# A change to a kernel

A Trainium2 kernel in raw Bass. Each change is traced through the code before it is run; then its result is given, and at the end why.

## The kernel

This version passes the check below. Parts that the changes do not touch are left out, as marked.

~~~python
import concourse.bass as bass
from concourse import mybir
from contextlib import ExitStack
def attention_moe_block(nc, x_in, wq_in, wk_in, wv_in, wo_in, gate_in, w13_in, w2_in,
                        sup_in, sdown_in, cos_in, sin_in, out):
    fp32 = mybir.dt.float32
    f32r = mybir.dt.float32r
    i32 = mybir.dt.int32
    u32 = mybir.dt.uint32
    ALU = mybir.AluOpType
    ACT = mybir.ActivationFunctionType
    X_AXIS = mybir.AxisListType.X
    P = 128
    TOK, C = x_in.shape
    KC = C // P
    NB = 2
    T = TOK // NB
    NT = TOK // P
    TB = T // P
    HD = 16
# ... lines 21 to 23 left out
    QC = 512
    NQC = T // QC
    TQ = QC // P
# ... lines 27 to 30 left out
    E = gate_in.shape[1] - 1
    TOPK = 4
    F2 = w13_in.shape[2] // KC
    F = F2 // 2
    FH = F // 2
    W13 = KC * F2
    WE = W13 + 2 * C
    BLK = P // 2
# ... lines 39 to 50 stand in the diff
    STEPS = HALVES // 2
    NSB, NPB, LAG = 3, 6, 2
# ... lines 53 to 59 stand in the diff
    with ctx:
        def keep(name, shape, dt=fp32):
            return ctx.enter_context(nc.sbuf_tensor(name, shape, dt))
        def sem(name):
            return ctx.enter_context(nc.semaphore(name))
        def sb(scope, name, shape, dt=fp32):
            return scope.enter_context(nc.sbuf_tensor(name, shape, dt))
        def ps(scope, name, cols):
            return scope.enter_context(nc.psum_tensor(name, [P, cols], fp32))
        xres = keep("xres", [P, NT, C])
        ident = keep("ident", [P, P])
        tri = keep("tri", [P, P], f32r)
        ones = keep("ones", [P, P], f32r)
        iota_e = keep("iota_e", [P, E])
# ... lines 74 to 79 stand in the diff
        lg = keep("lg", [P, NT, E + 1])
        top = keep("top", [P, NT, TOPK])
        chosen = keep("chosen", [P, NT, TOPK])
        rank = keep("rank", [P, NT, TOPK])
        rows = keep("rows", [P, NT, ROW])
        x2T = keep("x2T", [P, KC, TOK])
# ... lines 86 to 88 left out
        wqkv = sb(sa, "wqkv", [P, KC, C + 2 * KVC])
        wo_h = sb(sa, "wo_h", [P, KC, C], f32r)
        wo_l = sb(sa, "wo_l", [P, KC, C], f32r)
# ... lines 92 to 97 left out
        wo = sb(sa1, "wo", [P, KC, C])
# ... lines 99 to 115 left out
        probs = sb(sa2, "probs", [P, NPB, 2 * QC])
        enr = sb(sa2, "enr", [P, 2, QC])
# ... lines 118 to 129 left out
        hot = sb(sa2, "hot", [P, TQ, TOPK, E])
        mask = sb(sa2, "mask", [P, TQ, E], f32r)
        mask_sum = sb(sa2, "mask_sum", [P, E])
        hr = sb(sa2, "hr", [P, TQ, TOPK, E])
# ... lines 134 to 136 left out
        ring = sb(sm, "ring", [P, RING * WE])
        hot_base = sb(sm, "hot_base", [P, 2, TOPK, E])
        ex = sb(sm, "ex", [P, NT, E + 1])
        den = sb(sm, "den", [P, NT, 2])
        top4 = sb(sm, "top4", [P, NT, TOPK])
        sgate = sb(sm, "sgate", [P, NT])
        cnt = sb(sm, "cnt", [P, 8, E])
        cnt_i = sb(sm, "cnt_i", [P, 4, E], i32)
# ... lines 145 to 147 left out
        expert_of = sb(sm, "expert_of", [P, NTILE])
        expert_i = sb(sm, "expert_i", [1, 2, NTILE], i32)
        slot_f = sb(sm, "slot_f", [P, NT, TOPK])
        slot = sb(sm, "slot", [P, NT * TOPK], i32)
        sm5 = ExitStack()
        sup_h = sb(sm5, "sup_h", [P, KC, 2 * FS], f32r)
        sup_l = sb(sm5, "sup_l", [P, KC, 2 * FS], f32r)
        sdown_h = sb(sm5, "sdown_h", [P, NFS, C], f32r)
        sdown_l = sb(sm5, "sdown_l", [P, NFS, C], f32r)
        x2h = sb(sm5, "x2h", [P, KC, QC], f32r)
        x2l = sb(sm5, "x2l", [P, KC, QC], f32r)
        sg = sb(sm5, "sg", [P, 2, QC])
        sh = sb(sm5, "sh", [P, 3, QC])
        sm4 = ExitStack()
        sup = sb(sm4, "sup", [P, KC, 2 * FS])
        sdown = sb(sm4, "sdown", [P, NFS, C])
        sm4.close()
        shT_h = sb(sm5, "shT_h", [P, NFS, QC], f32r)
        shT_l = sb(sm5, "shT_l", [P, NFS, QC], f32r)
        sm5.close()
        sm6 = ExitStack()
# ... lines 169 to 185 stand in the diff
        p_xT = [ps(sp1, f"p_xT{i}", 512) for i in range(2)]
        p_qkv = [ps(sp1, f"p_qkv{i}", 512) for i in range(2)]
        p_st = [ps(sp1, f"p_st{i}", 4 * P) for i in range(3)]
        sp1.close()
        sp2 = ExitStack()
        p_s = [ps(sp2, f"p_s{i}", 2 * QC) for i in range(NSB)]
        p_o = ps(sp2, "p_o", QC)
        bench = ps(sp2, "bench", QC)
        sp2.close()
        sp5 = ExitStack()
        p_g = [ps(sp5, f"p_g{i}", QC) for i in range(2)]
        p_u = [ps(sp5, f"p_u{i}", QC) for i in range(2)]
# ... lines 198 to 202 left out
        p_xs = [ps(sp6, f"p_xs{i}", 512) for i in range(2)]
        p_gu = [ps(sp6, f"p_gu{i}", 512) for i in range(2)]
        p_hT = [ps(sp6, f"p_hT{i}", 512) for i in range(2)]
        p_y = [ps(sp6, f"p_y{i}", 512) for i in range(2)]
# ... lines 207 to 213 left out
        const_step = sem("const_step")
        init_ready = sem("init_ready")
        sorted_init = sem("sorted_init")
# ... lines 217 to 267 left out
        scattered = sem("scattered")
# ... lines 269 to 281 left out
        weights_slot = [sem(f"weights_slot{s}") for s in range(RING)]
        weights_arrived = sem("weights_arrived")
        w13_placed = sem("w13_placed")
        w2_placed = sem("w2_placed")
        xs_loaded = [sem(f"xs_loaded{s}") for s in range(NXS // LG)]
        xsT_in_psum = sem("xsT_in_psum")
        xsT_ready = sem("xsT_ready")
        gu_in_psum = sem("gu_in_psum")
        silu_ready = sem("silu_ready")
        h_ready = sem("h_ready")
# ... lines 292 to 300 stand in the diff
        out_stored = sem("out_stored")
        ROUNDS = NQC * NKV
        USTEPS = NQC * STEPS
        chain = [("encT", 0), ("encT", 1), ("proj", 0), ("proj", 1), ("x2T", 0), ("x2T", 1), ("route", 0), ("rank", 0)]
        behind = [0, 1, 2, 3, 10, 11, 15, 19]
        jobs = {u: [] for u in range(USTEPS + LAG + 2)}
        for r in range(ROUNDS):
            jobs[(r + 1) * TB + LAG].append(("turn", r, 0))
# ... lines 309 to 317 left out
        def block_cols(f):
            return slice(f * P, min(FS, (f + 1) * P))
        FS_LAST = FS - (NFS - 1) * P
        ENGINES = 4
        def stage_end(eng, n):
            eng.drain().then_inc(stage_done, 1)
            wait_apart(eng, stage_done, n * ENGINES)
        def wait_apart(eng, semaphore, count):
            if not isinstance(count, int):
# ... lines 327 to 334 stand in the diff
            sp.dma_start(xres[:, 0:TB, :], x_tiles[:, 0:TB, :]).then_inc(x_loaded, 16)
            sp.dma_start(wqkv[:, :, 0:C], wq_in.rearrange("(k p) n -> p k n", p=P)).then_inc(small_loaded, 16)
            sp.dma_start(wqkv[:, :, C:QK], wk_in.rearrange("(k p) n -> p k n", p=P)).then_inc(small_loaded, 16)
            sp.dma_start(wqkv[:, :, QK:], wv_in.rearrange("(k p) n -> p k n", p=P)).then_inc(small_loaded, 16)
            sp.dma_start(cos[:, :, :], cos_in).then_inc(small_loaded, 16)
            sp.dma_start(sin[:, :, :], sin_in).then_inc(small_loaded, 16)
            sp.dma_start(wo[:, :, :], wo_in.rearrange("(k p) n -> p k n", p=P)).then_inc(small_loaded, 16)
            sp.dma_start(gw[:, :, :], gate_in.rearrange("(k p) n -> p k n", p=P)).then_inc(small_loaded, 16)
            sp.dma_start(xres[:, TB:NT, :], x_tiles[:, TB:NT, :]).then_inc(x_loaded, 16)
# ... lines 344 to 352 stand in the diff
                sp.dma_start(ring[0:FH, s * WE + W13:(s + 1) * WE],
                             w2_in[bass.ds(e, 1), :, :].rearrange("a p n -> p (a n)")).then_inc(weights_slot[s], 16)
            def relay(e, s):
                sp.wait_ge(weights_slot[s], (e // RING + 1) * 32 if isinstance(e, int) else (e // RING + 1) * 32)
                sp.sem_inc(weights_arrived, 1)
            sp.wait_ge(stage_done, 2 * NB * ENGINES)
            both = "(k p) (two f) -> p k two f"
            to, frm = sup[:, :, :].rearrange("p k (two f) -> p k two f", two=2), sup_in.rearrange(both, p=P, two=2)
            for cols, loaded in ((slice(0, 2 * P), sup_first_loaded), (slice(2 * P, FS), sup_loaded)):
                for k in range(KC):
                    sp.dma_start(to[:, k, :, cols], frm[:, k, :, cols]).then_inc(loaded, 16)
            last = FS - (NFS - 1) * P
            sp.dma_start(sdown[:, 0:NFS - 1, :],
                         sdown_in[0:(NFS - 1) * P, :].rearrange("(k p) n -> p k n", p=P)).then_inc(sdown_loaded, 16)
            sp.dma_start(sdown[0:last, NFS - 1, :], sdown_in[(NFS - 1) * P:FS, :]).then_inc(sdown_loaded, 16)
            for e in range(RING):
                load_expert(e, e)
            for e in range(RING - RELAY):
                relay(e, e)
            sp.wait_ge(tables_ready, 1)
            def refill(e, s):
                free_at = sp.value_load(cnt_i[0:1, 3, bass.ds(e - RING, 1)], min_val=1, max_val=NTILE + 1)
                sp.wait_ge(tiles_done, free_at)
                load_expert(e, s)
                r = e - RELAY
                sp.wait_ge(weights_slot[(s - RELAY) % RING], ((r - (s - RELAY) % RING) // RING + 1) * 32
                           if isinstance(e, int) else rounds(r, (s - RELAY) % RING))
                sp.sem_inc(weights_arrived, 1)
            NR = (E - RING) // RING
            with sp.Fori(0, NR, 1) as j:
                for s in range(RING):
                    def rounds(r, slot_, j=j, s=s):
                        return (j + (2 if s >= RELAY else 1)) * 32
                    refill(j * RING + RING + s, s)
            for e in range(RING * (NR + 1), E):
# ... lines 388 to 399 stand in the diff
            for c in range(NT // TQ):
                sp.wait_ge(out_ready, c + 1)
                if c + NFIN < NT // TQ:
                    load_sums(c + NFIN)
                sp.dma_start(out_tiles[:, c * TQ:(c + 1) * TQ, :], xres[:, c * TQ:(c + 1) * TQ, :])\
                  .then_inc(out_stored, 16)
            sp.wait_ge(out_stored, 16 * (NT // TQ))
        @block.gpsimd
        def _(pool):
            g = nc.gpsimd
# ... lines 410 to 417 stand in the diff
            g.memset(eps[:, 0:1], 1e-5)
            g.memset(eps[:, 1:2], 1e-6)
            g.memset(macc[:, 0, :].bitcast(fp32), 0.0)
# ... lines 421 to 439 stand in the diff
                    n = b * TB + i + 1
                    if i >= 2:
                        pool.wait_ge(stack_in_psum, 3 * (n - 2))
                    wait_apart(pool, roped, n)
                    k_src = qkr[:, i % 2, C:QK].rearrange("p (h o d) -> p h o d", o=1, d=HD)\
                        .to_broadcast([P, NKV, SLOTS, HD])
# ... lines 446 to 451 left out
                for qc in range(NQC):
                    tile = b * TB + qc * TQ
                    wait_apart(pool, xn2_ready, tile + TQ)
                    nc.gpsimd.tensor_copy(rows[:, bass.ds(tile, TQ), 0:C], xn2[:, :, :]).then_inc(rows_copied, 1)
                    wait_apart(pool, xt2_ready, 2 * (2 * b + qc) + 2)
                    nc.gpsimd.tensor_copy(x2T[:, :, bass.ds(tile * P, QC)].rearrange("p k (q t) -> p q k t", t=P),
# ... lines 458 to 464 stand in the diff
                for k in range(TOPK):
                    pool.indirect_dma_start(
# ... lines 467 to 491 stand in the diff
                return nc.scalar.activation(o, i_, ACT.Copy, **kw)
            def project_out(b, i):
                act.wait_ge(qkv_in_psum, b * TB + i + 1)
                pq = p_qkv[i % 2]
                nc.scalar.activation(sq_junk[:, 0:C], pq[:, 0:C], ACT.Square, scale=float(C) ** -0.5,
                                     accum_out=msq[:, i, 0:1]).then_inc(squares, 1)
                nc.scalar.activation(sq_junk[:, C:QK], pq[:, C:QK], ACT.Square, scale=float(KVC) ** -0.5,
                                     accum_out=msq[:, i, 1:2]).then_inc(squares, 1)
                copy(vext[:, i, :, 0:HD], pq[:, QK:QK + KVC].rearrange("p (h d) -> p h d", d=HD))
                copy(raw[:, i, :], pq[:, 0:QK]).then_inc(raw_ready, 1)
# ... lines 502 to 504 left out
            copy(wo_h[:, :, :], wo[:, :, :]).then_inc(wo_high, 1)
            with act.Fori(0, NB, 1) as b:
                for i in range(TB):
# ... lines 508 to 511 left out
                    copy(xnT[:, i % 2, :], p_xT[i % 2][:, 0:C]).then_inc(xT_ready, 1)
# ... lines 513 to 515 left out
                for i in range(TB):
                    for part in range(3):
                        act.wait_ge(stack_in_psum, b * 3 * TB + 3 * i + part + 1)
                        pst = p_st[part][:, :].rearrange("p (h t) -> p h t", t=P)
                        cols = slice(i * P, (i + 1) * P)
                        if part < 2:
                            last = copy(qst[:, 4 * part:4 * part + 4, cols], pst)
                        else:
                            copy(kst[0:64, 0, :, cols], pst[0:64])
                            last = copy(kst[64:128, 1, :, cols], pst[64:128])
                        last.then_inc(stack_ready, 1)
                stage_end(act, b * 2 + 1)
                for j in range(2 * USTEPS):
# ... lines 529 to 531 left out
                    nc.scalar.activation(probs[:, j % NPB, :], p_s[j % NSB][:, :], ACT.Exp,
                                         scale=float(HD) ** -0.5).then_inc(probs_ready, 1)
                stage_end(act, b * 2 + 2)
            def x2_high_part(c):
                if not isinstance(c, int) or c > 0:
                    act.wait_ge(sgu_in_psum, c * NFS)
                copy(x2h[:, :, :], x2T[:, :, bass.ds(c * QC, QC)]).then_inc(x2_high, 1)
            def shared_silu(c, f):
# ... lines 540 to 544 left out
                nc.scalar.activation(sg[0:pf, f % 2, :], p_g[f % 2][0:pf, :], ACT.Silu).then_inc(ssilu_ready, 1)
            def h_high_part(c, f):
                pf = min(P, FS - f * P)
                act.wait_ge(sh_ready, c * NFS + f + 1)
                if isinstance(c, int) and c == f == 0:
                    act.wait_ge(sup_split, NFS)
                    act.wait_ge(sdown_split, 1)
                if f == 0 and (not isinstance(c, int) or c > 0):
                    act.wait_ge(sdown_in_psum, c * TQ)
                copy(shT_h[0:pf, f, :], sh[0:pf, f % 3, :]).then_inc(h_high, 1)
            def shared_chunk(c, last_one):
# ... lines 556 to 560 left out
                if not last_one:
# ... lines 562 to 566 left out
            act.wait_ge(sup_first_loaded, 16 * KC)
            for f in range(NFS):
                if f == 2:
                    act.wait_ge(sup_loaded, 16 * KC)
                blk = block_cols(f)
                copy(two(sup_h)[:, :, :, blk], two(sup)[:, :, :, blk]).then_inc(sup_high, 1)
            act.wait_ge(sdown_loaded, 32)
            copy(sdown_h[:, 0:NFS - 1, :], sdown[:, 0:NFS - 1, :])
            copy(sdown_h[0:FS_LAST, NFS - 1, :], sdown[0:FS_LAST, NFS - 1, :]).then_inc(sdown_high, 1)
            shared_chunk(0, False)
            with act.Fori(1, NT // TQ - 1, 1) as c:
# ... lines 578 to 643 stand in the diff
            dve.wait_ge(consts_ready, 1)
            dve.wait_ge(x_loaded, 32)
            dve.wait_ge(small_loaded, 16 * 7)
            def rsqrt(value, y, t, eps_, step):
                step(v.tensor_scalar(value, value, eps_, None, ALU.add))
                step(v.tensor_single_scalar(y.bitcast(i32), value.bitcast(i32), 1, ALU.logical_shift_right))
                step(v.tensor_scalar(y.bitcast(i32), y.bitcast(i32), -1.0, float(0x5f3759df), ALU.mult, ALU.add))
                for _ in range(3):
                    step(v.tensor_tensor(t, y, y, ALU.mult))
                    step(v.scalar_tensor_tensor(out=t, in0=t, scalar=-0.5, in1=value, op0=ALU.mult, op1=ALU.mult))
                    step(v.scalar_tensor_tensor(out=y, in0=t, scalar=1.5, in1=y, op0=ALU.add, op1=ALU.mult))
# ... lines 655 to 658 left out
            with dve.Fori(0, NB, 1) as b:
# ... lines 660 to 664 left out
                for i in range(TB):
                    last = v.bn_stats(st[:, i, :], xres[:, bass.ds(b * TB + i, 1), :].rearrange("p a c -> p (a c)"))
# ... lines 667 to 674 left out
                for i in range(TB):
                    v.tensor_scalar(xn[:, i, :], xres[:, bass.ds(b * TB + i, 1), :].rearrange("p a c -> p (a c)"),
                                    mv[:, i, 0:1], rstd[:, i:i + 1], ALU.subtract, ALU.mult).then_inc(xn_ready, 1)
                for i in range(TB):
# ... lines 679 to 705 left out
                    v.tensor_tensor(qkr[:, d, :], rc_t[:, :], rs_t[:, :], ALU.add).then_inc(roped, 1)
# ... lines 707 to 718 left out
                def on_bench(kind, qc, h):
# ... lines 720 to 722 left out
                    if kind == "turn":
# ... lines 724 to 730 left out
                        v.tensor_tensor(enc[:, qc // NKV, :, r * G * HD:(r + 1) * G * HD]
                                        .rearrange("p t (g e) -> p t g e", e=HD), turned[:, :, :, 0:HD],
                                        rsum[:, qc % 2, :, :].unsqueeze(3).to_broadcast([P, TQ, G, HD]),
                                        ALU.mult).then_inc(bench_read, 1)
# ... lines 735 to 774 left out
                    elif kind == "route":
# ... lines 776 to 797 left out
                        with nc.allow_low_precision(reason="sums of at most 4 ones are exact"):
                            v.tensor_reduce(mask[:, :, :], hot[:, :, :, :].rearrange("p t k e -> p t e k"), X_AXIS,
                                            ALU.add).then_inc(mask_ready, 1)
                    elif kind == "rank":
                        v.tensor_tensor(hr[:, :, :, :], hot[:, :, :, :],
                                        bank[:, 0:TQ * E].rearrange("p (t o e) -> p t o e", o=1, t=TQ)
                                        .to_broadcast([P, TQ, TOPK, E]), ALU.mult).then_inc(bench_read, 1)
# ... lines 805 to 810 left out
                        v.tensor_reduce(rank[:, four, :], hr[:, :, :, :], X_AXIS, ALU.add).then_inc(rank_ready, 1)
# ... lines 812 to 874 left out
            def x2_low_part(c):
                dve.wait_ge(x2_high, c + 1)
                part = x2T[:, :, bass.ds(c * QC, QC)]
# ... lines 878 to 903 left out
            def shared_sums(c):
                for q in range(TQ):
# ... lines 906 to 908 left out
                    v.scalar_tensor_tensor(out=xt, in0=p_d[q % 2][:, 0:C], scalar=sgate[:, one], in1=xt,
                                           op0=ALU.mult, op1=ALU.add).then_inc(shared_added, 1)
            def shared_chunk(c, last_one):
# ... lines 912 to 916 left out
                if not last_one:
# ... lines 918 to 937 left out
            for h in range(2):
                half = slice(h * BLK, (h + 1) * BLK)
                v.tensor_copy(expert_of[half, :], p_eid[half, h * P:h * P + NTILE])
            v.tensor_copy(expert_i[:, :, :], p_eid[0:1, 0:2 * P].rearrange("p (h t) -> p h t", h=2)[:, :, 0:NTILE])\
                .then_inc(tables_ready, 1)
            shared_sums(0)
            with dve.Fori(1, NT // TQ - 1, 1) as c:
# ... lines 945 to 1000 stand in the diff
            tr = nc.tensor.transpose
            def project(b, i):
                n = b * TB + i + 1
                pe.wait_ge(xT_ready, n)
                if i >= 2:
                    pe.wait_ge(raw_ready, n - 2)
                for k in range(KC):
                    last = mm(p_qkv[i % 2][:, 0:C + 2 * KVC], xnT[:, i % 2, k * P:(k + 1) * P], wqkv[:, k, :],
                              start=(k == 0), stop=(k == KC - 1))
# ... lines 1010 to 1012 left out
            with pe.Fori(0, NB, 1) as b:
                for i in range(TB):
# ... lines 1015 to 1019 left out
                    for k in range(KC):
                        last = tr(p_xT[d][:, k * P:(k + 1) * P], xn[:, i, k * P:(k + 1) * P], ident[:, :])
# ... lines 1022 to 1025 left out
                for i in range(TB):
                    n = b * TB + i + 1
                    for part in range(3):
                        if part == 0:
                            pe.wait_ge(q_split, n)
                        if part == 2:
                            pe.wait_ge(k_split, n)
                        if i >= 1:
                            pe.wait_ge(stack_ready, b * 3 * TB + 3 * (i - 1) + part + 1)
                        for h in range(4):
                            src = (qsplit[:, i % 2, 2 * (4 * part + h):2 * (4 * part + h) + 2, :, :]
                                   .rearrange("p h s e -> p (h s e)") if part < 2 else
# ... lines 1038 to 1060 left out
                def on_bench(kind, qc, h):
# ... lines 1062 to 1086 left out
                    elif kind == "proj":
                        for q in range(2):
                            for k in range(KC):
                                at = slice(q * C + k * P, q * C + (k + 1) * P)
# ... lines 1091 to 1094 left out
                    elif kind == "route":
                        for t in range(TQ):
                            for k in range(KC):
                                at = t % 2 * C + k * P
                                last = mm(bank[:, t * (E + 1):(t + 1) * (E + 1)], xt2[:, t // 2, at:at + P],
                                          gw[:, k, :], start=(k == 0), stop=(k == KC - 1))
                    else:
                        for t in range(TQ):
                            at = t * E
# ... lines 1104 to 1120 left out
            mm(p_tot[:, 0:E], ones[:, :], macc[:, 0, :], start=True, stop=True).then_inc(totals_in_psum, 1)
            def shared_gate_up(c, f):
# ... lines 1123 to 1128 left out
                for o, dst in ((0, p_g), (FS, p_u)):
                    for k in range(KC):
# ... lines 1131 to 1133 left out
                        mm(dst[f % 2][0:pf, :], high, x_high, start=(k == 0), stop=False)
                        mm(dst[f % 2][0:pf, :], high, x_low, start=False, stop=False)
                        last = mm(dst[f % 2][0:pf, :], low, x_high, start=False, stop=(k == KC - 1))
                last.then_inc(sgu_in_psum, 1)
            def shared_down(c):
                def part(q, f):
# ... lines 1140 to 1142 left out
                    mm(p_d[q % 2][:, 0:C], h_high_, high, start=(f == 0), stop=False)
                    mm(p_d[q % 2][:, 0:C], h_high_, low, start=False, stop=False)
                    return mm(p_d[q % 2][:, 0:C], h_low_, high, start=False, stop=(f == NFS - 1))
                pe.wait_ge(h_split, c * NFS + NFS - 1)
                for q in range(2):
                    for f in range(NFS - 1):
                        part(q, f)
                pe.wait_ge(h_split, c * NFS + NFS)
                for q in range(2):
                    part(q, NFS - 1).then_inc(sdown_in_psum, 1)
                for q in range(2, TQ):
                    pe.wait_ge(shared_added, c * TQ + q - 1)
                    for f in range(NFS):
                        last = part(q, f)
# ... lines 1157 to 1163 left out
            for h in range(2):
                last = mm(p_eid[:, h * P:(h + 1) * P], eid_b[:, h, :], ident[:, :], start=True, stop=True)
            last.then_inc(eid_in_psum, 1)
            shared_down(0)
            with pe.Fori(1, NT // TQ, 1) as c:
                for f in range(NFS):
# ... lines 1170 to 1238 stand in the diff
    C, P = 256, 128
    E, F2, _ = a["ffn_w13"].shape
    F = a["ffn_w2"].shape[2]
    x = a["attn_x"].reshape(-1, C)
    w13 = a["ffn_w13"].transpose(0, 2, 1).reshape(E, C // P, P, F2).transpose(0, 2, 1, 3).reshape(E, P, -1)
    w2 = a["ffn_w2"].transpose(0, 2, 1).reshape(E, 2, F // 2, C).transpose(0, 2, 1, 3).reshape(E, F // 2, -1)
    HD, T = 16, a["attn_x"].shape[1]
# ... lines 1246 to 1272 left out
~~~

## The check

Each version is built for the chip and then run in the instruction-level simulator with its race detector on. The run must end, and the outputs must be finite and agree with the reference within bounds. A version can fail by a data race, a semaphore race, a deadlock, NaN or inf, wrong values, a read of memory that it has not written, or a refusal by the build. The simulator fills memory that was never written with NaN and refuses most reads of bytes that still belong to an earlier tile.

## Change 1, to the kernel above

~~~diff
--- before.py
+++ after.py
@@ -39,12 +39,14 @@
     NTILE = ((TOK * TOPK + (BLK - 1) * (E - 1)) // BLK + 1 + 1) // 2
     RING = 8
     RELAY = 2
-    ROW = C + 1 + 2 * TOPK
-    R_ID, R_W, R_E = C, C + 1, C + 1 + TOPK
-    NACC = 3
+    ROW = C + 1 + 3 * TOPK
+    R_PAD, R_TO, R_W, R_E = C, C + 1, C + 1 + TOPK, C + 1 + 2 * TOPK
+    PLACES = TOK + P
     NXS = 12
-    NFIN = 3
+    NYS = 6
+    NFIN = 2
     LG = 4
+    NGRP = (NTILE + LG - 1) // LG
     FS = sup_in.shape[1] // 2
     NFS = (FS + P - 1) // P
     HALVES = 2 * NKV * (T // P)
@@ -53,7 +55,8 @@
     def dram(name, shape, dt):
         return nc.dram_tensor(name, shape, dt, kind="Internal").ap()
     sorted_rows = dram("sorted_rows", (NTILE * P, ROW), fp32)
-    acc = [dram(f"token_sum{a}", (TOK + P, C), fp32) for a in range(NACC)]
+    expert_out = dram("expert_out", (TOPK * PLACES, C), fp32)
+    from_choice = expert_out.rearrange("(k r) c -> k r c", k=TOPK)
     x_tiles = x_in.rearrange("(t p) c -> p t c", p=P)
     out_tiles = out.rearrange("(t p) c -> p t c", p=P)
     ctx = ExitStack()
@@ -74,6 +77,8 @@
         eps = keep("eps", [P, 2])
         init_row = keep("init_row", [P, ROW])
         token_id = keep("token_id", [P, NT], i32)
+        places = keep("places", [P, NT, TOPK], i32)
+        pad_id = keep("pad_id", [P, 1], i32)
         iota_i = keep("iota_i", [P, E], i32)
         gw = keep("gw", [P, KC, E + 1])
         macc = keep("macc", [P, 2, E], f32r)
@@ -169,17 +174,18 @@
         sm7 = ExitStack()
         placed = sb(sm7, "placed", [P, 4, 2, WE])
         sm7.close()
-        fin = sb(sm6, "fin", [P, NACC, NFIN, TQ, C])
-        rest = sb(sm6, "rest", [P, 4 * 2 * WE - NACC * NFIN * TQ * C])
+        fin = sb(sm6, "fin", [P, TOPK, NFIN, TQ, C])
+        rest = sb(sm6, "rest", [P, 4 * 2 * WE - TOPK * NFIN * TQ * C])
         xs = sb(sm6, "xs", [P, NXS, ROW])
-        second_id = sb(sm6, "second_id", [BLK, NXS, 2])
         xsT = sb(sm6, "xsT", [P, 2, C])
         hg = sb(sm6, "hg", [P, 2, F])
         hh = sb(sm6, "hh", [P, 2, F])
         hT = sb(sm6, "hT", [FH, 2, 2 * P])
-        cw4 = sb(sm6, "cw4", [P, NXS, TOPK])
-        cw = sb(sm6, "cw", [P, NXS])
-        ys = sb(sm6, "ys", [P, NXS, C])
+        mine = sb(sm6, "mine", [P, 2, LG, TOPK])
+        picks = sb(sm6, "picks", [P, 2, LG, 2, TOPK])
+        cw = sb(sm6, "cw", [P, NTILE, 2])
+        goes_to = sb(sm6, "goes_to", [P, NTILE], i32)
+        ys = sb(sm6, "ys", [P, NYS, C])
         sm6.close()
         sm.close()
         sp1 = ExitStack()
@@ -292,9 +298,12 @@
         hT_in_psum = sem("hT_in_psum")
         hT_ready = sem("hT_ready")
         tiles_done = sem("tiles_done")
+        mine_found = sem("mine_found")
+        picks_made = sem("picks_made")
         cw_ready = sem("cw_ready")
+        goes_to_ready = sem("goes_to_ready")
         y_ready = sem("y_ready")
-        y_added = [sem(f"y_added{a}") for a in range(NACC)]
+        y_out = [sem(f"y_out{s}") for s in range(NYS)]
         acc_loaded = [sem(f"acc_loaded{c}") for c in range(NT // TQ)]
         acc_summed = sem("acc_summed")
         out_ready = sem("out_ready")
@@ -327,8 +336,6 @@
                 count = eng.to_reg(count)
                 eng.wait_ge(consts_ready, 1)
             eng.wait_ge(semaphore, count)
-        def adds_before(g, d, h):
-            return g * (2 * NXS // NACC) + (2 * d + h) // NACC
         block = ctx.enter_context(nc.Block())
         @block.sync
         def _(sp):
@@ -344,9 +351,6 @@
             sp.wait_ge(init_ready, 1)
             sp.dma_start(sorted_rows.rearrange("(t p) c -> p t c", p=P),
                          init_row[:, :].unsqueeze(1).to_broadcast([P, NTILE, ROW])).then_inc(sorted_init, 16)
-            for a in range(NACC):
-                sp.dma_start(acc[a].rearrange("(t p) c -> p t c", p=P),
-                             init_row[:, 0:C].unsqueeze(1).to_broadcast([P, TOK // P + 1, C])).then_inc(sorted_init, 16)
             def load_expert(e, s):
                 sp.dma_start(ring[:, s * WE:s * WE + W13],
                              w13_in[bass.ds(e, 1), :, :].rearrange("a p n -> p (a n)")).then_inc(weights_slot[s], 16)
@@ -388,12 +392,12 @@
                 refill(e, e % RING)
             for e in range(E - RELAY, E):
                 relay(e, e % RING)
-            for a in range(NACC):
-                sp.wait_ge(y_added[a], 16 * ((2 * NTILE - a + NACC - 1) // NACC))
+            for s in range(NYS):
+                sp.wait_ge(y_out[s], 16 * ((NTILE - s + NYS - 1) // NYS))
             def load_sums(c):
-                for a in range(NACC):
-                    sp.dma_start(fin[:, a, c % NFIN, :, :],
-                                 acc[a][c * QC:(c + 1) * QC, :].rearrange("(t p) c -> p t c", p=P))\
+                for k in range(TOPK):
+                    sp.dma_start(fin[:, k, c % NFIN, :, :],
+                                 from_choice[k, c * QC:(c + 1) * QC, :].rearrange("(t p) c -> p t c", p=P))\
                       .then_inc(acc_loaded[c], 16)
             for c in range(NFIN):
                 load_sums(c)
@@ -410,8 +414,9 @@
             g.memset(init_row[:, 0:R_E], 0.0)
             g.memset(init_row[:, R_E:ROW], -1.0).then_inc(const_step, 1)
             pool.wait_ge(const_step, 1)
-            g.iota(init_row[:, R_ID:R_ID + 1].bitcast(i32), [[0, 1]], base=TOK, channel_multiplier=1)\
-                .then_inc(init_ready, 1)
+            g.iota(pad_id[:, :], [[0, 1]], base=TOK, channel_multiplier=1).then_inc(const_step, 1)
+            pool.wait_ge(const_step, 2)
+            g.tensor_copy(init_row[:, R_PAD:R_PAD + 1], pad_id[:, :]).then_inc(init_ready, 1)
             g.memset(ident[:, :], 0.0)
             g.memset(tri_whole[:, :], 1.0)
             g.memset(ones[:, :].bitcast(fp32), 1.0)
@@ -421,19 +426,21 @@
             g.memset(vext[:, :, :, HD:HD + 1], 1.0)
             g.memset(vext[:, :, :, HD + 1:32], 0.0)
             g.iota(token_id[:, :], [[P, NT]], base=0, channel_multiplier=1)
+            g.iota(places[:, :, :], [[P, NT], [PLACES, TOPK]], base=0, channel_multiplier=1)
             g.iota(iota_i[:, :], [[1, E]], base=0, channel_multiplier=0).then_inc(const_step, 1)
-            pool.wait_ge(const_step, 2)
+            pool.wait_ge(const_step, 3)
             g.memset(kst[64:128, 0, :, :].bitcast(fp32), 0.0).then_inc(const_step, 1)
-            pool.wait_ge(const_step, 3)
+            pool.wait_ge(const_step, 4)
             g.memset(kst[0:64, 1, :, :].bitcast(fp32), 0.0).then_inc(const_step, 1)
-            pool.wait_ge(const_step, 4)
+            pool.wait_ge(const_step, 5)
             g.tensor_copy(iota_e[:, :], iota_i[:, :])
-            g.tensor_copy(rows[:, :, R_ID].bitcast(i32), token_id[:, :])
+            g.memset(rows[:, :, R_PAD], 0.0)
+            g.tensor_copy(rows[:, :, R_TO:R_TO + TOPK], places[:, :, :])
             g.affine_select(out=ident[:, :], in_=ident[:, :], compare_op=ALU.not_equal, fill=1.0, base=0,
                             pattern=[[-1, P]], channel_multiplier=1)
             g.affine_select(out=tri_whole[:, :], in_=tri_whole[:, :], compare_op=ALU.is_gt, fill=0.0, base=0,
                             pattern=[[1, P]], channel_multiplier=-1).then_inc(const_step, 1)
-            pool.wait_ge(const_step, 5)
+            pool.wait_ge(const_step, 6)
             g.tensor_copy(tri[:, :], tri_whole[:, :]).then_inc(consts_ready, 1)
             with pool.Fori(0, NB, 1) as b:
                 for i in range(TB):
@@ -458,7 +465,7 @@
                                           xt2[:, :, :].rearrange("p h (q k t) -> p (h q) k t", q=2, k=KC))\
                         .then_inc(x2T_copied, 1)
                 stage_end(pool, b * 2 + 2)
-            pool.wait_ge(sorted_init, 16 * (1 + NACC))
+            pool.wait_ge(sorted_init, 16)
             for t in range(NT):
                 if t % TQ == 0:
                     pool.wait_ge(slots_ready, t // TQ + 1)
@@ -467,25 +474,13 @@
                         sorted_rows, bass.IndirectOffsetOnAxis(ap=slot[:, t * TOPK + k:t * TOPK + k + 1], axis=0),
                         rows[:, t, :], None).then_inc(scattered, 16)
             stage_end(pool, 2 * NB + 1)
-            def add_tile(g, d, reuse):
-                i = g * NXS + d
-                wait_apart(pool, y_ready, i + 1)
-                for h in range(2):
-                    ids = xs[0:BLK, d % NXS, R_ID:R_ID + 1] if h == 0 else second_id[:, d % NXS, 0:1]
-                    a = (2 * d + h) % NACC
-                    if reuse or 2 * d + h >= NACC:
-                        wait_apart(pool, y_added[a], adds_before(g, d, h) * 16)
-                    pool.indirect_dma_start(
-                        acc[a], bass.IndirectOffsetOnAxis(ap=ids.bitcast(i32), axis=0),
-                        ys[h * BLK:(h + 1) * BLK, d % NXS, :], None, compute_op=ALU.add).then_inc(y_added[a], 16)
-            NG = NTILE // NXS
-            for i in range(NXS):
-                add_tile(0, i, False)
-            with pool.Fori(1, NG, 1) as g:
-                for d in range(NXS):
-                    add_tile(g, d, True)
-            for i in range(NG * NXS, NTILE):
-                add_tile(i // NXS, i % NXS, True)
+            for i in range(NTILE):
+                if i % LG == 0:
+                    pool.wait_ge(goes_to_ready, i // LG + 1)
+                pool.wait_ge(y_ready, i + 1)
+                pool.indirect_dma_start(
+                    expert_out, bass.IndirectOffsetOnAxis(ap=goes_to[:, i:i + 1], axis=0),
+                    ys[:, i % NYS, :], None).then_inc(y_out[i % NYS], 16)
         @block.scalar
         def _(act):
             def copy(o, i_, **kw):
@@ -578,66 +573,56 @@
                 shared_chunk(c, False)
             shared_chunk(NT // TQ - 1, True)
             stage_end(act, 2 * NB + 1)
-            def load_group(g, k):
-                first_tile = g * NXS + k * LG
-                n = min(LG, NTILE - first_tile) if isinstance(g, int) else LG
-                if not isinstance(g, int) or g > 0:
-                    for a in range(NACC):
-                        blocks = 2 * LG * (k + 1) - 2 * NXS
-                        act.wait_ge(y_added[a], (g * (2 * NXS // NACC) + (blocks - a + NACC - 1) // NACC) * 16)
-                place, loaded = k % (NXS // LG), xs_loaded[k % (NXS // LG)]
-                from_rows = sorted_rows[bass.ds(first_tile * P, n * P), :].rearrange("(t p) c -> p t c", p=P)
-                act.dma_start(xs[:, place * LG:place * LG + n, :], from_rows).then_inc(loaded, 16)
-                act.dma_start(second_id[:, place * LG:place * LG + n, :], from_rows[BLK:P, :, R_ID:R_ID + 2])\
-                    .then_inc(loaded, 16)
-            def tile(g, d, first, ahead=True, place=True):
-                i = g * NXS + d
-                if place:
+            def load_group(q):
+                n = min(LG, NTILE - q * LG)
+                if q >= NXS // LG:
+                    act.wait_ge(xsT_in_psum, (q - NXS // LG + 1) * LG)
+                    act.wait_ge(goes_to_ready, q - NXS // LG + 1)
+                place = q % (NXS // LG)
+                from_rows = sorted_rows[q * LG * P:(q * LG + n) * P, :].rearrange("(t p) c -> p t c", p=P)
+                act.dma_start(xs[:, place * LG:place * LG + n, :], from_rows).then_inc(xs_loaded[place], 16)
+            def experts(i):
+                e = [act.value_load(expert_i[0:1, h, i:i + 1], min_val=0, max_val=E - 1) for h in range(2)]
+                return act.snap(e[1] + 1), [act.snap((e_ % RING) * WE + W13) for e_ in e]
+            def place_down(i, arrived, at):
+                wait_apart(act, weights_arrived, arrived)
+                for h in range(2):
+                    last = copy(placed[0:FH, i % 4, h, W13:], ring[0:FH, bass.ds(at[h], 2 * C)])
+                last.then_inc(w2_placed, 1)
+            def turn(i):
+                act.wait_ge(hT_in_psum, i + 1)
+                if i >= 2:
+                    act.wait_ge(tiles_done, i - 1)
+                copy(hT[:, i % 2, :], p_hT[i % 2][0:FH, 0:2 * P]).then_inc(hT_ready, 1)
+            def weigh(i):
+                if i % LG == 0:
+                    act.wait_ge(cw_ready, i // LG + 1)
+                if i >= NYS:
+                    act.wait_ge(y_out[i % NYS], 16 * (i // NYS))
+                act.wait_ge(tiles_done, i + 1)
+                copy(ys[:, i % NYS, :], p_y[i % 2][:, 0:C], scale=cw[:, i, 1:2]).then_inc(y_ready, 1)
+            act.wait_ge(scattered, 16 * NT * TOPK)
+            load_group(0)
+            load_group(1)
+            place_down(0, *experts(0))
+            for i in range(NTILE):
+                if i + 1 < NTILE:
                     coming = experts(i + 1)
                 act.wait_ge(gu_in_psum, i + 1)
-                if not first:
+                if i >= 2:
                     act.wait_ge(h_ready, i - 1)
-                nc.scalar.activation(hg[:, d % 2, :], p_gu[d % 2][:, 0:F], ACT.Silu).then_inc(silu_ready, 1)
-                if not (first and d == 0):
-                    turn(i - 1, d - 1, first)
-                if not first:
-                    weigh(i - 2, d - 2)
-                if place:
-                    place_down(d + 1, *coming)
-                if ahead and d % LG == 0:
-                    k = d // LG + 1
-                    load_group(g + k // (NXS // LG), k % (NXS // LG))
-            def experts(i):
-                e = [act.value_load(expert_i[0:1, h, bass.ds(i, 1)], min_val=0, max_val=E - 1) for h in range(2)]
-                return act.snap(e[1] + 1), [act.snap((e_ % RING) * WE + W13) for e_ in e]
-            def place_down(d, arrived, at):
-                wait_apart(act, weights_arrived, arrived)
-                for h in range(2):
-                    last = copy(placed[0:FH, d % 4, h, W13:], ring[0:FH, bass.ds(at[h], 2 * C)])
-                last.then_inc(w2_placed, 1)
-            def turn(i, d, first):
-                act.wait_ge(hT_in_psum, i + 1)
-                if not first:
-                    act.wait_ge(tiles_done, i - 1)
-                copy(hT[:, d % 2, :], p_hT[d % 2][0:FH, 0:2 * P]).then_inc(hT_ready, 1)
-            def weigh(i, d, reuse=True):
-                act.wait_ge(tiles_done, i + 1)
-                act.wait_ge(cw_ready, i + 1)
-                copy(ys[:, d % NXS, :], p_y[d % 2][:, 0:C], scale=cw[:, d % NXS:d % NXS + 1]).then_inc(y_ready, 1)
-            act.wait_ge(scattered, 16 * NT * TOPK)
-            load_group(0, 0)
-            place_down(0, *experts(0))
-            for i in range(NXS):
-                tile(0, i, i < 2)
-            NG = NTILE // NXS
-            with act.Fori(1, NG - 1, 1) as g:
-                for d in range(NXS):
-                    tile(g, d, False)
-            for i in range((NG - 1) * NXS, NTILE):
-                tile(i // NXS, i % NXS, False, i // LG + 1 < (NTILE + LG - 1) // LG, i + 1 < NTILE)
-            turn(NTILE - 1, (NTILE - 1) % NXS, False)
-            weigh(NTILE - 2, (NTILE - 2) % NXS)
-            weigh(NTILE - 1, (NTILE - 1) % NXS)
+                nc.scalar.activation(hg[:, i % 2, :], p_gu[i % 2][:, 0:F], ACT.Silu).then_inc(silu_ready, 1)
+                if i >= 1:
+                    turn(i - 1)
+                if i + 1 < NTILE:
+                    place_down(i + 1, *coming)
+                if i >= 2:
+                    weigh(i - 2)
+                if i % LG == 0 and i // LG + 2 < NGRP:
+                    load_group(i // LG + 2)
+            turn(NTILE - 1)
+            weigh(NTILE - 2)
+            weigh(NTILE - 1)
         @block.vector
         def _(dve):
             v = nc.vector
@@ -945,56 +930,71 @@
                 shared_chunk(c, False)
             shared_chunk(NT // TQ - 1, True)
             stage_end(dve, 2 * NB + 1)
-            def evacuate(i, d, first):
+            def evacuate(i):
                 dve.wait_ge(xsT_in_psum, i + 1)
-                if not first:
+                if i >= 2:
                     dve.wait_ge(gu_in_psum, i - 1)
-                v.tensor_copy(xsT[:, d % 2, :], p_xs[d % 2][:, 0:C]).then_inc(xsT_ready, 1)
+                v.tensor_copy(xsT[:, i % 2, :], p_xs[i % 2][:, 0:C]).then_inc(xsT_ready, 1)
             def experts(i):
-                e = [dve.value_load(expert_i[0:1, h, bass.ds(i, 1)], min_val=0, max_val=E - 1) for h in range(2)]
+                e = [dve.value_load(expert_i[0:1, h, i:i + 1], min_val=0, max_val=E - 1) for h in range(2)]
                 return dve.snap(e[1] + 1), [dve.snap((e_ % RING) * WE) for e_ in e]
-            def place_gate_up(i, d, arrived, at):
-                if not (isinstance(i, int) and i < 4):
-                    wait_apart(dve, gu_in_psum, i - 3)
+            def place_gate_up(i, arrived, at):
+                if i >= 4:
+                    dve.wait_ge(gu_in_psum, i - 3)
                 wait_apart(dve, weights_arrived, arrived)
                 for h in range(2):
-                    last = v.tensor_copy(placed[:, d % 4, h, 0:W13], ring[:, bass.ds(at[h], W13)])
+                    last = v.tensor_copy(placed[:, i % 4, h, 0:W13], ring[:, bass.ds(at[h], W13)])
                 last.then_inc(w13_placed, 1)
-            def tile_h(i, d, first, last_one, early, place=True):
-                if place:
+            def pick_choice(q, part):
+                n = min(LG, NTILE - q * LG)
+                place, tiles, two_ = q % (NXS // LG) * LG, slice(q * LG, q * LG + n), q % 2
+                rows_ = xs[:, place:place + n, :]
+                if part == 0:
+                    dve.wait_ge(xs_loaded[q % (NXS // LG)], (q // (NXS // LG) + 1) * 16)
+                    v.tensor_tensor(mine[:, two_, 0:n, :], rows_[:, :, R_E:R_E + TOPK],
+                                    expert_of[:, tiles].unsqueeze(2).to_broadcast([P, n, TOPK]), ALU.is_equal)\
+                        .then_inc(mine_found, 1)
+                elif part == 1:
+                    dve.wait_ge(mine_found, q + 1)
+                    v.tensor_tensor(picks[:, two_, 0:n, :, :],
+                                    rows_[:, :, R_TO:R_TO + 2 * TOPK].rearrange("p t (a k) -> p t a k", a=2),
+                                    mine[:, two_, 0:n, :].unsqueeze(2).to_broadcast([P, n, 2, TOPK]), ALU.mult)\
+                        .then_inc(picks_made, 1)
+                elif part == 2:
+                    dve.wait_ge(picks_made, q + 1)
+                    v.tensor_reduce(cw[:, tiles, :], picks[:, two_, 0:n, :, :], X_AXIS, ALU.add).then_inc(cw_ready, 1)
+                else:
+                    dve.wait_ge(cw_ready, q + 1)
+                    v.tensor_tensor(goes_to[:, tiles], cw[:, tiles, 0], rows_[:, :, R_PAD], ALU.add)\
+                        .then_inc(goes_to_ready, 1)
+            evacuate(0)
+            for i in range(2):
+                place_gate_up(i, *experts(i))
+            for i in range(NTILE):
+                if i + 2 < NTILE:
                     coming = experts(i + 2)
-                if not last_one:
-                    evacuate(i + 1, d + 1, first)
-                v.scalar_tensor_tensor(out=cw4[:, d % NXS, :], in0=xs[:, d % NXS, R_E:R_E + TOPK],
-                                       scalar=expert_of[:, bass.ds(i, 1)], in1=xs[:, d % NXS, R_W:R_W + TOPK],
-                                       op0=ALU.is_equal, op1=ALU.mult, accum_out=cw[:, d % NXS:d % NXS + 1])\
-                    .then_inc(cw_ready, 1)
+                if i + 1 < NTILE:
+                    evacuate(i + 1)
+                if i // LG < NGRP - 1 or i % LG == 0:
+                    for part in range(4) if i // LG == NGRP - 1 else (i % LG,):
+                        pick_choice(i // LG, part)
                 dve.wait_ge(silu_ready, i + 1)
-                if not early:
+                if i >= 2:
                     dve.wait_ge(hT_in_psum, i - 1)
-                v.tensor_tensor(hh[:, d % 2, :], hg[:, d % 2, :], p_gu[d % 2][:, F:F2], ALU.mult)\
+                v.tensor_tensor(hh[:, i % 2, :], hg[:, i % 2, :], p_gu[i % 2][:, F:F2], ALU.mult)\
                     .then_inc(h_ready, 1)
-                if place:
-                    place_gate_up(i + 2, d + 2, *coming)
-            evacuate(0, 0, True)
-            for i in range(2):
-                place_gate_up(i, i, *experts(i))
-            for i in range(NXS):
-                tile_h(i, i, i < 1, False, i < 2)
-            NG = NTILE // NXS
-            with dve.Fori(1, NG, 1) as g:
-                for d in range(NXS):
-                    tile_h(g * NXS + d, d, False, False, False)
-            for i in range(NG * NXS, NTILE):
-                tile_h(i, i % NXS, False, i == NTILE - 1, False, i + 2 < NTILE)
+                if i + 2 < NTILE:
+                    place_gate_up(i + 2, *coming)
             for c in range(NT // TQ):
                 xr = xres[:, c * TQ:(c + 1) * TQ, :]
-                dve.wait_ge(acc_loaded[c], 16 * NACC)
-                for a in range(1, NACC):
-                    v.tensor_tensor(fin[:, 0, c % NFIN, :, :], fin[:, 0, c % NFIN, :, :], fin[:, a, c % NFIN, :, :], ALU.add)\
-                        .then_inc(acc_summed, 1)
-                    dve.wait_ge(acc_summed, c * (NACC - 1) + a)
-                v.tensor_tensor(xr, xr, fin[:, 0, c % NFIN, :, :], ALU.add).then_inc(out_ready, 1)
+                part = [fin[:, k, c % NFIN, :, :] for k in range(TOPK)]
+                dve.wait_ge(acc_loaded[c], 16 * TOPK)
+                v.tensor_tensor(part[0], part[0], part[1], ALU.add)
+                v.tensor_tensor(part[2], part[2], part[3], ALU.add).then_inc(acc_summed, 1)
+                dve.wait_ge(acc_summed, 2 * c + 1)
+                v.tensor_tensor(part[0], part[0], part[2], ALU.add).then_inc(acc_summed, 1)
+                dve.wait_ge(acc_summed, 2 * c + 2)
+                v.tensor_tensor(xr, xr, part[0], ALU.add).then_inc(out_ready, 1)
         @block.tensor
         def _(pe):
             mm = nc.tensor.matmul
@@ -1170,69 +1170,53 @@
                     shared_gate_up(c, f)
                 shared_down(c)
             stage_end(pe, 2 * NB + 1)
-            def turn_rows(i, d, round_, first):
-                if d % LG == 0:
-                    pe.wait_ge(xs_loaded[d % NXS // LG], (round_ + d // NXS + 1) * 32)
-                if not first:
+            def turn_rows(i):
+                if i % LG == 0:
+                    pe.wait_ge(xs_loaded[i % NXS // LG], (i // NXS + 1) * 16)
+                if i >= 2:
                     pe.wait_ge(xsT_ready, i - 1)
                 for k in range(KC):
-                    last = tr(p_xs[d % 2][:, k * P:(k + 1) * P], xs[:, d % NXS, k * P:(k + 1) * P], ident[:, :])
+                    last = tr(p_xs[i % 2][:, k * P:(k + 1) * P], xs[:, i % NXS, k * P:(k + 1) * P], ident[:, :])
                 last.then_inc(xsT_in_psum, 1)
-            def gate_up(i, d, first):
+            def gate_up(i):
                 pe.wait_ge(w13_placed, i + 1)
                 pe.wait_ge(xsT_ready, i + 1)
-                if not first:
+                if i >= 2:
                     pe.wait_ge(h_ready, i - 1)
                 for k in range(KC):
                     for h in range(2):
-                        last = mm(p_gu[d % 2][h * BLK:(h + 1) * BLK, 0:F2],
-                                  xsT[:, d % 2, k * P + h * BLK:k * P + (h + 1) * BLK],
-                                  placed[:, d % 4, h, k * F2:(k + 1) * F2], start=(k == 0), stop=(k == KC - 1))
+                        last = mm(p_gu[i % 2][h * BLK:(h + 1) * BLK, 0:F2],
+                                  xsT[:, i % 2, k * P + h * BLK:k * P + (h + 1) * BLK],
+                                  placed[:, i % 4, h, k * F2:(k + 1) * F2], start=(k == 0), stop=(k == KC - 1))
                 last.then_inc(gu_in_psum, 1)
-            def turn_h(i, d, first):
+            def turn_h(i):
                 pe.wait_ge(h_ready, i + 1)
-                if not first:
+                if i >= 2:
                     pe.wait_ge(hT_ready, i - 1)
                 for k in range(2):
-                    last = tr(p_hT[d % 2][0:FH, k * P:(k + 1) * P], hh[:, d % 2, k * FH:(k + 1) * FH], ident[:, :])
+                    last = tr(p_hT[i % 2][0:FH, k * P:(k + 1) * P], hh[:, i % 2, k * FH:(k + 1) * FH], ident[:, :])
                 last.then_inc(hT_in_psum, 1)
-            def down(i, d, first):
+            def down(i):
                 pe.wait_ge(w2_placed, i + 1)
                 pe.wait_ge(hT_ready, i + 1)
-                if not first:
+                if i >= 2:
                     pe.wait_ge(y_ready, i - 1)
                 for k in range(2):
                     for h in range(2):
-                        last = mm(p_y[d % 2][h * BLK:(h + 1) * BLK, 0:C],
-                                  hT[:, d % 2, k * P + h * BLK:k * P + (h + 1) * BLK],
-                                  placed[0:FH, d % 4, h, W13 + k * C:W13 + (k + 1) * C], start=(k == 0), stop=(k == 1))
+                        last = mm(p_y[i % 2][h * BLK:(h + 1) * BLK, 0:C],
+                                  hT[:, i % 2, k * P + h * BLK:k * P + (h + 1) * BLK],
+                                  placed[0:FH, i % 4, h, W13 + k * C:W13 + (k + 1) * C], start=(k == 0), stop=(k == 1))
                 last.then_inc(tiles_done, 1)
-            turn_rows(0, 0, 0, True)
-            def steady(g, d):
-                i = g * NXS + d
-                turn_rows(i + 1, d + 1, g, False)
-                gate_up(i, d, False)
-                turn_h(i - 1, d - 1, False)
-                down(i - 2, d - 2, False)
-            for i in range(NXS):
-                turn_rows(i + 1, i + 1, 0, i + 1 < 2)
-                gate_up(i, i, i < 2)
-                if i >= 1:
-                    turn_h(i - 1, i - 1, i - 1 < 2)
+            turn_rows(0)
+            for i in range(NTILE + 2):
+                if i + 1 < NTILE:
+                    turn_rows(i + 1)
+                if i < NTILE:
+                    gate_up(i)
+                if 1 <= i < NTILE + 1:
+                    turn_h(i - 1)
                 if i >= 2:
-                    down(i - 2, i - 2, i - 2 < 2)
-            NG = NTILE // NXS
-            with pe.Fori(1, NG, 1) as g:
-                for d in range(NXS):
-                    steady(g, d)
-            for i in range(NG * NXS, NTILE + 2):
-                if i + 1 < NTILE:
-                    turn_rows(i + 1, (i + 1) % NXS, (i + 1) // NXS, False)
-                if i < NTILE:
-                    gate_up(i, i % NXS, False)
-                if i - 1 < NTILE:
-                    turn_h(i - 1, (i - 1) % NXS, False)
-                down(i - 2, (i - 2) % NXS, False)
+                    down(i - 2)
 def _layout(inputs):
     import numpy as np
     a = {k.replace("L0_", ""): np.asarray(v) for k, v in inputs.items()}
~~~

### Trace

1. Hunks in order.
- Constants: ROW = C+1+3·TOPK = 269, R_ID becomes R_PAD, R_TO is added, NYS=6, NFIN=2, NGRP is added.
- DRAM: three `token_sum` tensors become one `expert_out` of TOPK·PLACES rows.
- SBUF: `places`, `pad_id`, `mine`, `picks`, `goes_to` are new; `cw` is per tile; `ys` has 6 slots; `fin` is [P,4,2,TQ,C]; `second_id` and `cw4` go.
- Semaphores: `mine_found`, `picks_made`, `goes_to_ready`, `y_out[6]`; `y_added` and `adds_before` go.
- SP: accumulator initialisation is dropped; the final wait and `load_sums` change.
- Pool: constants, `sorted_init` count, and a plain scatter instead of accumulating adds.
- ACT, DVE, PE: loops unrolled; `load_group`, `pick_choice`, `weigh` and the final sum are rewritten.

2. Sizes. E is not printed. The wait `2 * (2 * b + qc) + 2` suggests NQC=2, so T=1024, TOK=2048, NT=16, PLACES=2176. E=64 would give NTILE=96; it serves as the worked example.

3. Pool constants. `const_step` rises at the memset (1), the `pad_id` iota (2), the `iota_i` iota (3), two `kst` memsets (4, 5) and the last affine_select (6). The waits 1 to 6 match. `init_row[:, R_PAD:R_PAD + 1]` is copied from `pad_id` after wait 2. `places` is read after wait 3, and its iota stands before the incrementing one. Values reach 3·2176+2047 = 8575, exact in fp32.

4. Row contents. A token row has R_PAD=0 and R_TO = token + k·PLACES. An unfilled row has R_PAD = TOK+p, zero R_TO and R_W, and R_E=-1. The writers of R_W and R_E in `rows` are left out. For a token row exactly one k matches the block's expert, so `goes_to` = token + k·PLACES. For a padding row it is 0 + TOK + p.

5. Are the rows read from `expert_out` all written, now that nothing initialises it? `load_sums` reads `from_choice[k, c*QC:(c+1)*QC, :]`, rows below TOK only. Each (token, k) is scattered once into `sorted_rows`, hence written once. The unwritten padding areas of k=1..3 are never read.

6. Group loads. Groups 0 and 1 come first, group 2 at i=0, group 3 at i=4. Group 3 reuses place 0 after `xsT_in_psum` ≥ 4 and `goes_to_ready` ≥ 1, covering PE's and DVE's reads of group 0. The last load is q=23 at i=84. One DMA adds 16; PE waits (i//12+1)·16 and DVE (q//3+1)·16, which match. No second load of a place is in flight while the first is awaited.

7. DVE picks. Parts 0 to 3 run at i=4q..4q+3, each behind the previous part's semaphore. The last group runs all four at i=92, since `range(4) if i // LG == NGRP - 1`. Part 1 has shape [P,n,2,4], three free dimensions, as the passing `hr` product has. The fp32 sum written to int32 `goes_to` is a whole number.

8. Deadlock from the new ACT order: `place_down(i + 1, ...)` now precedes `weigh(i - 2)`. While ACT is held there it has weighed through i-3. PE's `down(i-1)` needs `y_ready` ≥ i-2, which is met. In either order PE stands at `gate_up(i + 1)`, before `down(i-1)`, because DVE's placing of tile i+1 waits for the same weights. The tiles available to a refill are therefore the same.

9. Does `weigh` wait on DVE in a cycle? weigh(4q) needs part 2 at DVE tile 4q+2. That part stands before the wait on `silu_ready`, and ACT issues that silu before weigh anyway. weigh(6) needs `y_out[0]` ≥ 16, hence scatter 0 and `goes_to_ready` 1 from DVE tile 3. This closes.

10. Buffer reuse. `ys[:, i % NYS, :]` waits 16·(i//6) on its own semaphore, one DMA in flight per slot. `placed` slot (i+1)%4 was last used by tile i-3; turn(i-1) waited `tiles_done` ≥ i-2. SP's final waits are (96-s+5)//6 = 16 DMAs per slot, 256 each. `fin` overlays `placed` only after those. `fin` takes 8192 words against 9216 before, and `ys` shrinks by 6 KiB; the kept tensors grow by about 0.5 KiB.

11. Final sums. `part[2]`'s add increments `acc_summed`, and the wait 2c+1 follows both first adds on one in-order engine. The next wait, 2c+2, guards `xr`. `load_sums(c + NFIN)` follows `out_ready` c+1. `acc_loaded[c]` reaches 64.

12. Do the scatters of different tiles write the same DRAM bytes? Tile i's padding row at partition p goes to row TOK+p of `expert_out`, and tile j's padding row at p goes to the same row. In the example 8192 rows plus the block tails leave unused tiles at the end when few experts have worst-case counts. Those tiles write all of rows 2048..2175. Partition 63 or 127 of partly filled blocks also repeats in nearby tiles.

13. What orders two such scatters? Pool waits `goes_to_ready` and `y_ready`, both about inputs. Apart from SP's final waits, `y_out` is awaited only by ACT, for the slot used six tiles before. Scatters i and i+1 can be in flight together. The Trainium skill's page on DMA says nothing orders DMAs across the 16 engines, and that only the completion semaphore orders two DMAs. The removed `wait_apart(pool, y_added[a], ...)` did this per accumulator.

14. Is it harmless? The rows are never read, so values stay right. By the check's terms it is still two unordered writes to the same DRAM. The passing scatters into `sorted_rows` use distinct slots, so they do not show that overlapping indirect writes are tolerated. Whether the detector resolves indirect addresses is not settled by the printed lines.

15. Weighing. Waits, counts, shapes and values all close. The one conflict is the write-write overlap on rows TOK+p of `expert_out` between scatters up to five tiles apart. A detector that follows actual addresses will report it; one that does not will let a numerically right kernel pass. The forecast leans narrowly to a data race.

Verdict before the run: it fails with a data race (chance of passing: 46 in 100).

### Result

The version failed with a data race.

~~~text
RaceCondition: Single-core race (core 0)
WRITE(expert_out) without proper synchronization with prior op WRITE(expert_out) that updates y_out2 to 16, but this WRITE only waited on y_out2 >= 0. Both are SDMA packets (numbered per (queue, engine) ring, over the whole run, in the order their producers registered them): prior is packet #66 on SWDGE queue 0 (qPoolDynamic) engine 13; current is packet #67 on SWDGE queue 0 (qPoolDynamic) engine 13: same ring (engine 13), but no packet from #66 up to (not including) #67 carries DMB or WB, and a bit on the later packet itself orders nothing before it. Remedy: DMB or WB on the earlier packet (o [cut]
Prior Instruction I-834 :  PL DMACopy out=[dt.float32@expert_out_set:[[256, 8704], [1, 256]]] in=[dt.float32@ys_set+512:[[1536, 128], [1, 256]], dt.int32@goes_to_set+2:[[94, 128], [1, 1]], R[Pool_last_index_832]] queue=qPoolDynamic mode=Copy oob_is_err=True cce_op=AluOpType.bypass single_packet=False ant_dge_precooked=False  update:S[y_out2]+=16
Current Instruction I-838 :  PL DMACopy out=[dt.float32@expert_out_set:[[256, 8704], [1, 256]]] in=[dt.float32@ys_set+768:[[1536, 128], [1, 256]], dt.int32@goes_to_set+3:[[94, 128], [1, 1]], R[Pool_last_index_836]] queue=qPoolDynamic mode=Copy oob_is_err=True cce_op=AluOpType.bypass single_packet=False ant_dge_precooked=False  update:S[y_out3]+=16
~~~

## Trying a fix

Steps 12 and 13 found it. Prior I-834 scatters tile 2 (`ys_set+512`, `y_out2`); current I-838 scatters tile 3 (`ys_set+768`). Padding needs distinct rows; serializing scatters would give up their overlap. The message is cut within its remedy.

~~~diff
--- before.py
+++ after.py
@@ -42,5 +42,6 @@
     ROW = C + 1 + 3 * TOPK
     R_PAD, R_TO, R_W, R_E = C, C + 1, C + 1 + TOPK, C + 1 + 2 * TOPK
-    PLACES = TOK + P
+    PLACES = TOK
+    PADS = NTILE * P
     NXS = 12
     NYS = 6
@@ -56,6 +57,6 @@
         return nc.dram_tensor(name, shape, dt, kind="Internal").ap()
     sorted_rows = dram("sorted_rows", (NTILE * P, ROW), fp32)
-    expert_out = dram("expert_out", (TOPK * PLACES, C), fp32)
-    from_choice = expert_out.rearrange("(k r) c -> k r c", k=TOPK)
+    expert_out = dram("expert_out", (PADS + TOPK * PLACES, C), fp32)
+    from_choice = expert_out[PADS:PADS + TOPK * PLACES, :].rearrange("(k r) c -> k r c", k=TOPK)
     x_tiles = x_in.rearrange("(t p) c -> p t c", p=P)
     out_tiles = out.rearrange("(t p) c -> p t c", p=P)
@@ -415,5 +416,5 @@
             g.memset(init_row[:, R_E:ROW], -1.0).then_inc(const_step, 1)
             pool.wait_ge(const_step, 1)
-            g.iota(pad_id[:, :], [[0, 1]], base=TOK, channel_multiplier=1).then_inc(const_step, 1)
+            g.iota(pad_id[:, :], [[0, 1]], base=0, channel_multiplier=1).then_inc(const_step, 1)
             pool.wait_ge(const_step, 2)
             g.tensor_copy(init_row[:, R_PAD:R_PAD + 1], pad_id[:, :]).then_inc(init_ready, 1)
@@ -427,5 +428,5 @@
             g.memset(vext[:, :, :, HD + 1:32], 0.0)
             g.iota(token_id[:, :], [[P, NT]], base=0, channel_multiplier=1)
-            g.iota(places[:, :, :], [[P, NT], [PLACES, TOPK]], base=0, channel_multiplier=1)
+            g.iota(places[:, :, :], [[P, NT], [PLACES, TOPK]], base=PADS, channel_multiplier=1)
             g.iota(iota_i[:, :], [[1, E]], base=0, channel_multiplier=0).then_inc(const_step, 1)
             pool.wait_ge(const_step, 3)
@@ -966,6 +967,10 @@
                 else:
                     dve.wait_ge(cw_ready, q + 1)
-                    v.tensor_tensor(goes_to[:, tiles], cw[:, tiles, 0], rows_[:, :, R_PAD], ALU.add)\
-                        .then_inc(goes_to_ready, 1)
+                    for j in range(n):
+                        t = q * LG + j
+                        last = v.scalar_tensor_tensor(out=goes_to[:, t:t + 1], in0=rows_[:, j, R_PAD:R_PAD + 1],
+                                                      scalar=float(t * P), in1=cw[:, t, 0:1],
+                                                      op0=ALU.add, op1=ALU.max)
+                    last.then_inc(goes_to_ready, 1)
             evacuate(0)
             for i in range(2):
~~~

Padding of tile t goes to row t·P+p, below PADS = 94·128 = 12032. A token row keeps its place because it is at least 12032 and the other term of the max is at most 11904. All destinations are then distinct, and fp32 holds them exactly. SBUF use and semaphore counts stay as they were. The risks are the small fp32-to-int32 instruction, the sliced DRAM pattern and a later fault hidden by this one; a pass is likelier. Chance of passing: 82 in 100.

The patched version passed the check.

The pass confirms that distinct destinations cure the fault, and that the `goes_to` written through `ALU.max` gives right values. The patch adds no order and keeps the plain scatters overlapping. It gives up memory, 20224 rows of `expert_out` against 8704 with TOK=2048, and one add per group becomes one instruction per tile. Another place to mend is Pool's scatter loop, with a wait. The patched version was not run on a chip.

## Why change 1 failed

The rule is in both the message and the Trainium skill's page on DMA: a write is not ordered after an earlier write by sharing its ring, and between these two scatters there is no barrier and no wait on the earlier one's semaphore. Before the change, `wait_apart(pool, y_added[a], ...)` stood before each reuse of an accumulator.

A chip would keep right values: rows TOK to TOK+127 are never loaded by `load_sums`, and both writers put zeros there, scaled by a zero `cw`. Not run on a chip.

The trace in hindsight. The forecast was right. Steps 12 and 13 decided it. Step 2's "NTILE=96" rested on a guessed E; the step 94 of `goes_to_set` gives NTILE 94. Hence step 10's "16 DMAs per slot, 256 each" is false here: (94-s+5)//6 is 16 for slots 0 to 3 and 15, so 240, for slots 4 and 5. The guess TOK=2048 fits the 8704 rows. Step 14's doubt is settled: the patched version's equally unordered scatters to distinct rows are accepted, so the detector follows actual addresses.

To carry over. When waits between indirect DMAs that write one tensor are taken away, check that any two of them that no wait orders have distinct destination indices, padding rows included and even for rows nobody reads. Where two share an index, keep a wait on the earlier one's completion semaphore between them.
